# A change to a kernel

A Trainium2 kernel in raw Bass. Each change is traced through the code before it is run; then its result is given, and at the end why.

## The inputs

From the reference program:

~~~python
kernel_name = 'mk_rec_standalone_d1_rec_r8_21c91a'
~~~

The reference program's inputs, by name, type and shape:

~~~text
r_dense: float32 [512, 13]
r_sparse_idx: int32 [512, 26]
L0_rec_emb_tables: float32 [26, 12500, 64]
L0_rec_dw1: float32 [13, 64]
L0_rec_db1: float32 [64]
L0_rec_dw2: float32 [64, 64]
L0_rec_db2: float32 [64]
L0_rec_ow1: float32 [2079, 512]
L0_rec_ob1: float32 [512]
L0_rec_ow2: float32 [512, 256]
L0_rec_ob2: float32 [256]
L0_rec_ow3: float32 [256, 128]
L0_rec_ob3: float32 [128]
L0_rec_ow4: float32 [128, 1]
L0_rec_ob4: float32 [1]
~~~

## The kernel

This version passes the check below. Lines that stand in the diff are not repeated here, as marked.

~~~python
from contextlib import ExitStack
import concourse.bass as bass
from concourse import mybir
B = 512
NF = 26
V = 12500
D = 64
ND = 13
NE = NF + 1
H1, H2, H3 = 512, 256, 128
P = 128
TILES = B // P
LAST = TILES - 1
FIELD_CHUNKS = NF // 2
# ... lines 15 to 20 stand in the diff
DENSE_PLACE = SLOTS - 1
IDLE_PLACE = 2 * SLOTS - 1
# ... lines 23 to 39 stand in the diff
OW4 = OW3 + 2 * H3
OB2, OB3, OB4 = OW4 + 1, OW4 + 3, OW4 + 4
SMALL_COLS = OW4 + 5
F32 = mybir.dt.float32
I32 = mybir.dt.int32
ACT = mybir.ActivationFunctionType
ALU = mybir.AluOpType
def place(field):
    return EVEN_PLACE + field // 2 if field % 2 == 0 else ODD_PLACES[field // 2]
def build(nc, idx, tables, dense_pack, small_pack, w1, out):
    with ExitStack() as ctx:
        def sb(name, shape, dt=F32):
            return ctx.enter_context(nc.sbuf_tensor(name, shape, dt))
        def ps(name, shape):
            return ctx.enter_context(nc.psum_tensor(name, shape, F32))
        def sem(name):
            return ctx.enter_context(nc.semaphore(name))
        idx_raw = sb("idx_raw", [P, TILES, NF], I32)
        idx_wrap = sb("idx_wrap", [P, TILES, NF], I32)
# ... lines 59 to 73 stand in the diff
        y = sb("y", [1, B])
        ident = small[:, IDENT:IDENT + P]
        ow2 = small[:, OW2:OW2 + 4 * H2].rearrange("p (k n) -> p k n", k=4)
        ow3 = small[:, OW3:OW3 + 2 * H3].rearrange("p (k n) -> p k n", k=2)
# ... lines 78 to 85 stand in the diff
        idx_step = sem("idx_step")
        rows_ready = sem("rows_ready")
        rows_done = sem("rows_done")
        dense_in = sem("dense_in")
        small_in = sem("small_in")
# ... lines 91 to 104 stand in the diff
        acc_done = sem("acc_done")
        z1_done = sem("z1_done")
# ... lines 107 to 131 stand in the diff
            if g == 2:
                return bank.rearrange("p (h s b) -> p h s b", h=2, s=2)
            return bank.rearrange("p (c b) -> p c b", b=P)
# ... lines 135 to 151 stand in the diff
            sp.dma_start(idx_raw[:, 1:TILES, :], idx[:, 1:TILES, :]).then_inc(later_idx_in, 16)
# ... lines 153 to 163 stand in the diff
        def _(pool):
            nc.gpsimd.iota(table_base[:], pattern=[[0, TILES], [V, NF]], base=0,
                           channel_multiplier=0).then_inc(base_made, 1)
            pool.wait_ge(rows_ready, 1)
            for t in range(TILES):
                if t == 1:
# ... lines 170 to 183 stand in the diff
            nc.tensor.matmul(dense_mm1, dense_sb[0:ND, DENSE_W1:DENSE_W1 + D],
                             dense_sb[0:ND, DENSE_X:DENSE_X + B], start=True, stop=True).then_inc(dense_mm, 1)
            pe.wait_ge(dense_act, 1)
# ... lines 187 to 243 stand in the diff
                    pe.wait_ge(z1_done, t + step + 1)
# ... lines 245 to 311 stand in the diff
            act.dma_start(small[:], small_pack).then_inc(small_in, 16)
            act.wait_ge(dense_in, 16)
            act.wait_ge(dense_mm, 1)
# ... lines 315 to 370 stand in the diff
            def row_numbers(n, tiles, done):
                nc.vector.tensor_scalar(idx_wrap[:, tiles, :], idx_raw[:, tiles, :], 0, V, ALU.is_lt, ALU.mult) \
                  .then_inc(idx_step, 1)
                dve.wait_ge(idx_step, n + 1)
                nc.vector.scalar_tensor_tensor(idx_pos[:, tiles, :], idx_raw[:, tiles, :], -V,
                                               idx_wrap[:, tiles, :], ALU.max, ALU.add).then_inc(idx_step, 1)
                dve.wait_ge(idx_step, n + 2)
                dve.wait_ge(base_made, 1)
                nc.vector.scalar_tensor_tensor(rows[:, tiles, :], idx_pos[:, tiles, :], V - 1,
                                               table_base[:, tiles, :], ALU.min, ALU.add).then_inc(done, 1)
            row_numbers(0, slice(0, 1), rows_ready)
            dve.wait_ge(later_idx_in, 16)
# ... lines 383 to 432 stand in the diff
        return np.asarray(inputs[name])
    ow1 = given("L0_rec_ow1")
    w1 = np.zeros((P, CHUNKS, H1), ow1.dtype)
    fields = ow1[D:NE * D].reshape(FIELD_CHUNKS, P, H1)
    w1[:, 0:FIELD_CHUNKS] = fields.transpose(1, 0, 2)
    places = [DENSE_PLACE, *(place(s) for s in range(NF))]
    for g in range(1, NE):
# ... lines 440 to 448 stand in the diff
    dense_pack[:, DENSE_W2:DENSE_W2 + D] = given("L0_rec_dw2")
    dense_pack[:, DENSE_B1] = given("L0_rec_db1")
    dense_pack[:, DENSE_B2] = given("L0_rec_db2")
    small = np.zeros((P, SMALL_COLS), ow1.dtype)
    small[:, IDENT:IDENT + P] = np.eye(P, dtype=ow1.dtype)
    small[:, OW2:OW2 + 4 * H2] = given("L0_rec_ow2").reshape(4, P, H2).transpose(1, 0, 2).reshape(P, -1)
    small[:, OW3:OW3 + 2 * H3] = given("L0_rec_ow3").reshape(2, P, H3).transpose(1, 0, 2).reshape(P, -1)
    small[:, OW4:OW4 + 1] = given("L0_rec_ow4")
    small[:, OB2:OB2 + 2] = given("L0_rec_ob2").reshape(2, P).T
    small[:, OB3] = given("L0_rec_ob3")
    small[0, OB4] = given("L0_rec_ob4")[0]
    idx = given("r_sparse_idx").reshape(TILES, P, NF).transpose(1, 0, 2)
    return {
        "idx": np.ascontiguousarray(idx),
        "tables": given("L0_rec_emb_tables").reshape(NF * V, D),
        "dense_pack": dense_pack,
        "small_pack": small,
        "w1": w1,
    }
def kernel(**inputs):
    import concourse.bacc as bacc
    from concourse.bass_utils import run_bass_kernel_spmd
    nc = bacc.Bacc("TRN2", target_bir_lowering=False, num_devices=1)
    arrays = lay_out(inputs)
    args = [nc.dram_tensor(name, a.shape, mybir.dt.from_np(a.dtype), kind="ExternalInput").ap()
            for name, a in arrays.items()]
    out = nc.dram_tensor("out", (1, B), F32, kind="ExternalOutput").ap()
    build(nc, *args, out)
    got = run_bass_kernel_spmd(nc, [arrays], core_ids=[0])
    return got.results[0]["out"].reshape(B, 1)
~~~

## The check

Each version is built for the chip and then run in the instruction-level simulator with its race detector on. The run must end, and the outputs must be finite and agree with the reference within bounds. A version can fail by a data race, a semaphore race, a deadlock, NaN or inf, wrong values, a read of memory that it has not written, or a refusal by the build. The simulator fills memory that was never written with NaN and refuses most reads of bytes that still belong to an earlier tile.

## Change 1, to the kernel above

~~~diff
--- before.py
+++ after.py
@@ -15,6 +15,8 @@
 QUAD = 32
 GROUPS = [(0, 4), (4, 8), (8, 12), (12, 13)]
 NG = len(GROUPS)
+COLUMN_TILES = [0, 2]
+MATRIX_TILES = [1, 3]
 SLOTS = 7
 QUAD_SLOTS = [6, 6, 7, 7]
 PLACES = 4 * SLOTS
@@ -23,17 +25,37 @@
 EVEN_PLACE = 2 * SLOTS
 ODD_PLACES = [0, 1, 2, 3, 7, 8, 9, 10, 4, 5, 11, 12, 27]
 ONES_ROW = PLACES
-CHUNKS = FIELD_CHUNKS + SLOTS
+GROUP = P // 4
+HALF = GROUP // 2
+WHOLE_CHUNKS = 7
+def pair_steps():
+    steps, column = [], 0
+    for c in range(FIELD_CHUNKS):
+        for g, n in ([(2 * c, 2)] if c < WHOLE_CHUNKS else [(2 * c, 1), (2 * c + 1, 1)]):
+            steps.append((c, g, n, g + n, column))
+            column += n * (g + n)
+    return steps, column
+STEPS, COLUMNS = pair_steps()
+STEPS_UP_TO = [sum(1 for step in STEPS if step[0] <= c) for c in range(FIELD_CHUNKS)]
+PARTS = 3
+PART = (COLUMNS + PARTS - 1) // PARTS
+PRODUCT = max(n * rows for _, _, n, rows, _ in STEPS)
+PRODUCTS = 3
+SLOT_CHUNK = FIELD_CHUNKS
+COLUMN_CHUNK = SLOT_CHUNK + SLOTS
+CONST_CHUNK = COLUMN_CHUNK + PARTS
+CHUNKS = CONST_CHUNK + 1
 W_GROUP = 4
 W_GROUPS = CHUNKS // W_GROUP
-GROUP = P // 4
-HALF = GROUP // 2
-EARLY = LAST * P
-ECHOES = 3
-LAG = 2
+PACE = 192
+HELD_TILE = 2
+HOLDS = [7, 10]
+UNPACED_FROM = 18
 Z1_STEPS = [(0, 1), (1, 2), (2, 4)]
 K1 = H1 // P
 LAYER2_STEPS = [[(0, 0)], [(0, 1), (1, 0), (1, 1)], [(0, 2), (0, 3), (1, 2), (1, 3)]]
+ALL_OF_LAYER2 = [[(m, k) for m in range(2) for k in range(K1)]]
+PART_SAMPLES = [slice(0, 2 * P), slice(2 * P, 3 * P), slice(3 * P, 4 * P)]
 DENSE_X, DENSE_W1, DENSE_W2, DENSE_B1, DENSE_B2 = 0, B, B + D, B + 2 * D, B + 2 * D + 1
 DENSE_COLS = B + 2 * D + 2
 IDENT, OW2, OW3 = 0, P, P + 4 * H2
@@ -59,15 +81,20 @@
         idx_pos = sb("idx_pos", [P, TILES, NF], I32)
         table_base = sb("table_base", [P, TILES, NF], I32)
         rows = sb("rows", [P, TILES, NF], I32)
-        gathered = sb("gathered", [P, TILES, NF, D])
+        gathered = sb("gathered", [P, TILES, NE, D])
+        pace = sb("pace", [P, TILES * NF, PACE], mybir.dt.uint8)
         dense_sb = sb("dense_sb", [D, DENSE_COLS])
         small = sb("small", [P, SMALL_COLS])
         dense_h = sb("dense_h", [D, B])
-        dense_emb = sb("dense_emb", [D, B])
+        dense_emb = sb("dense_emb", [D + 1, B])
         w = sb("w", [P, CHUNKS, H1])
-        emb = sb("emb", [P, B, PLACES])
-        pairs = sb("pairs", [P, TILES, SLOTS, P])
-        z1 = sb("z1", [P, TILES, H1])
+        features = sb("features", [P, len(COLUMN_TILES), FIELD_CHUNKS, P])
+        product = sb("product", [P, PRODUCTS, PRODUCT, D])
+        columns = sb("columns", [P, len(COLUMN_TILES), COLUMNS])
+        columns_t = sb("columns_t", [PART, len(COLUMN_TILES), PARTS, P])
+        emb = sb("emb", [P, len(MATRIX_TILES) * P, PLACES])
+        pairs = sb("pairs", [P, len(MATRIX_TILES), SLOTS, P])
+        z1 = sb("z1", [P, 2, H1])
         z1t = sb("z1t", [P, K1, B])
         z2t = sb("z2t", [P, H2 // P, B])
         z3t = sb("z3t", [P, B])
@@ -78,8 +105,10 @@
         ow4 = small[:, OW4:OW4 + 1]
         turned = [ps(f"turned{i}", [P, 512]) for i in range(2)]
         inter = [ps(f"inter{i}", [P, 512]) for i in range(2)]
-        acc = [ps(f"acc{t}", [P, H1]) for t in range(TILES)]
+        acc = [ps(f"acc{i}", [P, H1]) for i in range(2)]
+        current = [ps(f"current{i}", [P, 512]) for i in range(2)]
         dense_mm1, dense_mm2 = inter[0][0:D, :], inter[1][0:D, :]
+        dense_turned = current[0][:, 0:len(COLUMN_TILES) * D]
         idx_in = sem("idx_in")
         later_idx_in = sem("later_idx_in")
         base_made = sem("base_made")
@@ -91,14 +120,22 @@
         w_in = [sem(f"w_in{i}") for i in range(W_GROUPS)]
         dense_mm = sem("dense_mm")
         dense_act = sem("dense_act")
+        dense_turn = sem("dense_turn")
+        dense_rows = sem("dense_rows")
         ones_set = sem("ones_set")
-        group_in = [[sem(f"group_in{t}_{g}") for g in range(NG)] for t in range(TILES)]
-        gathers_issued = sem("gathers_issued")
-        echo = sem("echo")
+        chunk_in = {t: [sem(f"chunk_in{t}_{c}") for c in range(FIELD_CHUNKS)] for t in COLUMN_TILES}
+        group_in = {t: [sem(f"group_in{t}_{g}") for g in range(NG)] for t in MATRIX_TILES}
+        gathers_held = sem("gathers_held")
         group_turned = sem("group_turned")
         kept_act = sem("kept_act")
         kept_dve = sem("kept_dve")
         dense_placed = sem("dense_placed")
+        current_set = sem("current_set")
+        multiplied = sem("multiplied")
+        summed = sem("summed")
+        columns_turn = sem("columns_turn")
+        columns_act = sem("columns_act")
+        columns_dve = sem("columns_dve")
         inter_done = sem("inter_done")
         moved_act = sem("moved_act")
         moved_dve = sem("moved_dve")
@@ -107,25 +144,30 @@
         z1_turn = sem("z1_turn")
         z1t_done = sem("z1t_done")
         z2_mm = sem("z2_mm")
-        z2_act = sem("z2_act")
-        z2_dve = sem("z2_dve")
+        z2_first = sem("z2_first")
+        z2_second = sem("z2_second")
         z3_mm = sem("z3_mm")
-        z3_act = sem("z3_act")
+        z3_done = sem("z3_done")
         y_mm = sem("y_mm")
         y_done = sem("y_done")
         y_out = sem("y_out")
         block = ctx.enter_context(nc.Block())
         def tile_of(t):
             return slice(t * P, (t + 1) * P)
+        def emb_tile(t):
+            i = MATRIX_TILES.index(t)
+            return slice(i * P, (i + 1) * P)
         def evens(t, g):
             c0, c1 = GROUPS[g]
-            return emb[:, tile_of(t), EVEN_PLACE + c0:EVEN_PLACE + c1].rearrange("p b c -> p c b")
+            if t in COLUMN_TILES:
+                return features[:, COLUMN_TILES.index(t), c0:c1, :]
+            return emb[:, emb_tile(t), EVEN_PLACE + c0:EVEN_PLACE + c1].rearrange("p b c -> p c b")
         def odds(t, g):
             c0, c1 = GROUPS[g]
             if g == 2:
-                return emb[0:D, tile_of(t), 0:2 * SLOTS].rearrange("p b (h s) -> p h s b", s=SLOTS)[:, :, 4:6, :]
+                return emb[0:D, emb_tile(t), 0:2 * SLOTS].rearrange("p b (h s) -> p h s b", s=SLOTS)[:, :, 4:6, :]
             first = ODD_PLACES[c0]
-            return emb[0:D, tile_of(t), first:first + c1 - c0].rearrange("p b c -> p c b")
+            return emb[0:D, emb_tile(t), first:first + c1 - c0].rearrange("p b c -> p c b")
         def turned_odds(g):
             c0, c1 = GROUPS[g]
             bank = turned[g % 2][D:P, 0:(c1 - c0) * P]
@@ -135,17 +177,30 @@
         def turned_all(g):
             c0, c1 = GROUPS[g]
             return turned[g % 2][:, 0:(c1 - c0) * P].rearrange("p (c b) -> p c b", b=P)
+        def two_rows(t, c):
+            return gathered[:, t, 1 + 2 * c:3 + 2 * c, :].rearrange("p f d -> p (f d)")
         def move(copy, t, k, quads):
+            i = MATRIX_TILES.index(t)
             for j in quads:
                 first = j * GROUP + k * HALF
                 for q in range(4):
                     top = QUAD_SLOTS[q]
                     src = inter[k][QUAD * j:QUAD * j + PLACES, 0:HALF * PLACES] \
                         .rearrange("p (n g) -> p g n", g=PLACES)[:, SLOTS * q:SLOTS * q + top, :]
-                    last = copy(pairs[QUAD * q:QUAD * q + PLACES, t, 0:top, first:first + HALF], src)
+                    last = copy(pairs[QUAD * q:QUAD * q + PLACES, i, 0:top, first:first + HALF], src)
             return last
+        def column_part(k):
+            return slice(k * PART, min((k + 1) * PART, COLUMNS))
+        def columns_turned(k):
+            part = column_part(k)
+            return inter[0][0:part.stop - part.start, k * P:(k + 1) * P]
         def z1_bank(t, step):
-            return (inter[0], inter[1], turned[0])[step] if t == LAST else acc[t]
+            return (inter[0], inter[1], turned[0])[step] if t == LAST else acc[t % 2]
+        z2_banks = [[inter[1][:, 0:2 * P], inter[1][:, 2 * P:4 * P]],
+                    [acc[0][:, 0:P], acc[0][:, P:2 * P]],
+                    [current[0][:, 0:P], current[1][:, 0:P]]]
+        z3_banks = [inter[1][:, 0:2 * P], acc[0][:, 2 * P:3 * P], turned[1][:, 0:P]]
+        y_banks = [inter[1][0:1, 2 * P:4 * P], acc[0][0:1, 3 * P:4 * P], inter[0][0:1, 0:P]]
         @block.sync
         def _(sp):
             sp.dma_start(idx_raw[:, 0:1, :], idx[:, 0:1, :]).then_inc(idx_in, 16)
@@ -153,11 +208,7 @@
             for g in range(W_GROUPS):
                 groups = slice(g * W_GROUP, (g + 1) * W_GROUP)
                 sp.dma_start(w[:, groups, :], w1[:, groups, :]).then_inc(w_in[g], 16)
-            for n in range(TILES * NF - LAG):
-                sp.wait_ge(gathers_issued, n + 1)
-                for _ in range(ECHOES):
-                    sp.sem_inc(echo, 1)
-            sp.wait_ge(y_done, 2)
+            sp.wait_ge(y_done, 3)
             sp.dma_start(out, y[:]).then_inc(y_out, 16)
             sp.wait_ge(y_out, 16)
         @block.gpsimd
@@ -170,14 +221,17 @@
                     pool.wait_ge(rows_done, 1)
                 for g, (c0, c1) in enumerate(GROUPS):
                     for s in range(2 * c0, 2 * c1):
-                        n = t * NF + s
-                        if n >= LAG:
-                            pool.wait_ge(echo, ECHOES * (n - LAG + 1))
+                        held = t == HELD_TILE and s in HOLDS
+                        landed = chunk_in[t][s // 2] if t in COLUMN_TILES else group_in[t][g]
                         pool.indirect_dma_start(
-                            out=gathered[:, t, s, :], out_offset=None, in_=tables,
+                            out=gathered[:, t, 1 + s, :], out_offset=None, in_=tables,
                             in_offset=bass.IndirectOffsetOnAxis(ap=rows[:, t, s:s + 1], axis=0),
-                            engine_sem=gathers_issued,
-                        ).then_inc(group_in[t][g], 16)
+                            engine_sem=gathers_held if held else None,
+                        ).then_inc(landed, 16)
+                        if held:
+                            pool.wait_ge(inter_done, HOLDS.index(s) + 1)
+                        elif t < LAST or s < UNPACED_FROM:
+                            nc.gpsimd.memset(pace[:, t * NF + s, :], 0)
         @block.tensor
         def _(pe):
             pe.wait_ge(dense_in, 16)
@@ -187,57 +241,96 @@
             nc.tensor.matmul(dense_mm2, dense_sb[:, DENSE_W2:DENSE_W2 + D],
                              dense_h[:], start=True, stop=True).then_inc(dense_mm, 1)
             pe.wait_ge(small_in, 16)
+            pe.wait_ge(dense_act, 2)
+            for i, t in enumerate(COLUMN_TILES):
+                mm = nc.tensor.transpose(dense_turned[:, i * D:(i + 1) * D], dense_emb[0:D, tile_of(t)],
+                                         ident[0:D, 0:D])
+            mm.then_inc(dense_turn, 1)
             def turn(t, g):
                 c0, c1 = GROUPS[g]
-                pe.wait_ge(group_in[t][g], 2 * (c1 - c0) * 16)
+                if t in COLUMN_TILES:
+                    for c in range(c0, c1):
+                        pe.wait_ge(chunk_in[t][c], 2 * 16)
+                else:
+                    pe.wait_ge(group_in[t][g], 2 * (c1 - c0) * 16)
                 if g >= 2:
                     kept(t, g - 2)
                 elif t:
                     kept(t - 1, g + 2)
                 for c in range(c0, c1):
-                    mm = nc.tensor.transpose(turned[g % 2][:, (c - c0) * P:(c - c0 + 1) * P],
-                                             gathered[:, t, 2 * c:2 * c + 2, :].rearrange("p f d -> p (f d)"), ident)
+                    mm = nc.tensor.transpose(turned[g % 2][:, (c - c0) * P:(c - c0 + 1) * P], two_rows(t, c), ident)
                 if t == LAST and g == NG - 1:
-                    moved(t - 1)
-                    mm = nc.tensor.transpose(inter[0][:, 0:P],
-                                             gathered[:, t, 2 * c0:2 * c0 + 2, :].rearrange("p f d -> p (f d)"), ident)
+                    pe.wait_ge(columns_dve, 1)
+                    mm = nc.tensor.transpose(inter[0][:, 0:P], two_rows(t, c0), ident)
                 mm.then_inc(group_turned, 1)
             def kept(t, g):
-                pe.wait_ge(kept_dve if g % 2 else kept_act, t * 2 + g // 2 + 1)
+                pe.wait_ge(kept_act, t * NG + g + 1)
                 if t == LAST and g == NG - 1:
-                    pe.wait_ge(kept_act, t * 2 + 3)
+                    pe.wait_ge(kept_dve, 1)
             def field_products(t, g, chunks=None):
                 if t == 0:
                     pe.wait_ge(w_in[g], 16)
                 kept(t, g)
                 for c in range(*(chunks or GROUPS[g])):
-                    nc.tensor.matmul(acc[t][:], emb[:, tile_of(t), place(2 * c)], w[:, c, :],
-                                     start=(c == 0), stop=False)
+                    stationary = features[:, COLUMN_TILES.index(t), c, :] if t in COLUMN_TILES \
+                        else emb[:, emb_tile(t), place(2 * c)]
+                    nc.tensor.matmul(acc[t % 2][:], stationary, w[:, c, :], start=(c == 0), stop=False)
+            def dense_product(t):
+                if t == 0:
+                    pe.wait_ge(ones_set, 3)
+                    pe.wait_ge(w_in[CONST_CHUNK // W_GROUP], 16)
+                nc.tensor.matmul(acc[t % 2][:], dense_emb[:, tile_of(t)], w[0:D + 1, CONST_CHUNK, :],
+                                 start=False, stop=False)
             def interactions(t, k):
                 if k == 0:
-                    if t == 0:
-                        pe.wait_ge(dense_placed, 1)
-                    kept(t, 2)
+                    pe.wait_ge(dense_placed, 1)
                     kept(t, 3)
-                    if t:
-                        moved(t - 1)
+                    if t == 1:
+                        pe.wait_ge(columns_act, 1)
+                    else:
+                        pe.wait_ge(columns_dve, 1)
+                if t == LAST and k == 1:
+                    pe.wait_ge(y_done, 1)
+                if t < LAST:
+                    pe.wait_ge(gathers_held, k + 1)
                 for n in range(HALF):
                     for j in range(4):
-                        b = t * P + j * GROUP + k * HALF + n
+                        b = emb_tile(t).start + j * GROUP + k * HALF + n
                         mm = nc.tensor.matmul(inter[k][QUAD * j:QUAD * j + PLACES, n * PLACES:(n + 1) * PLACES],
                                               emb[0:D, b, :], emb[0:D, b, :], start=True, stop=True)
                 mm.then_inc(inter_done, 1)
-            def moved(t):
-                pe.wait_ge(moved_act, t + 1)
-                pe.wait_ge(moved_dve, t + 1)
             def pair_product(t):
+                if t == 1:
+                    for g in range(SLOT_CHUNK // W_GROUP, (COLUMN_CHUNK - 1) // W_GROUP + 1):
+                        pe.wait_ge(w_in[g], 16)
+                pe.wait_ge(moved_act, MATRIX_TILES.index(t) + 1)
+                if t == LAST:
+                    pe.wait_ge(moved_dve, 1)
+                for s in range(SLOTS):
+                    mm = nc.tensor.matmul(acc[t % 2][:], pairs[:, MATRIX_TILES.index(t), s, :], w[:, SLOT_CHUNK + s, :],
+                                          start=False, stop=(s == SLOTS - 1))
+                mm.then_inc(acc_done, 1)
+            def columns_to_rows(t):
+                i = COLUMN_TILES.index(t)
+                pe.wait_ge(summed, (i + 1) * len(STEPS))
+                if t > 1:
+                    pe.wait_ge(moved_act, 1)
+                for k in range(PARTS):
+                    mm = nc.tensor.transpose(columns_turned(k), columns[:, i, column_part(k)], ident)
+                mm.then_inc(columns_turn, 1)
+            def column_product(t):
+                i = COLUMN_TILES.index(t)
                 if t == 0:
-                    pe.wait_ge(w_in[W_GROUPS - 2], 16)
-                    pe.wait_ge(w_in[W_GROUPS - 1], 16)
-                moved(t)
-                for s in range(SLOTS):
-                    mm = nc.tensor.matmul(acc[t][:], pairs[:, t, s, :], w[:, FIELD_CHUNKS + s, :],
-                                          start=False, stop=(s == SLOTS - 1))
+                    pe.wait_ge(w_in[COLUMN_CHUNK // W_GROUP], 16)
+                    pe.wait_ge(w_in[(CONST_CHUNK - 1) // W_GROUP], 16)
+                    pe.wait_ge(columns_act, 1)
+                else:
+                    pe.wait_ge(columns_dve, 1)
+                for k in range(PARTS):
+                    part = column_part(k)
+                    size = part.stop - part.start
+                    mm = nc.tensor.matmul(acc[t % 2][:], columns_t[0:size, i, k, :], w[0:size, COLUMN_CHUNK + k, :],
+                                          start=False, stop=(k == PARTS - 1))
                 mm.then_inc(acc_done, 1)
             def z1_to_features(t, steps):
                 for step, (k0, k1) in enumerate(steps):
@@ -245,67 +338,78 @@
                     bank = z1_bank(t, step)
                     for k in range(k0, k1):
                         mm = nc.tensor.transpose(bank[:, k * P:(k + 1) * P],
-                                                 z1[:, t, k * P:(k + 1) * P], ident)
+                                                 z1[:, t % 2, k * P:(k + 1) * P], ident)
                     mm.then_inc(z1_turn, 1)
-            def layer2(samples, done, steps, banks):
-                n = samples.stop - samples.start
+            def layer2(part, done, steps, banks):
+                samples = PART_SAMPLES[part]
                 for step, products in enumerate(steps):
                     pe.wait_ge(z1t_done, done + step + 1)
                     for m, k in products:
-                        mm = nc.tensor.matmul(banks[m][:, 0:n], ow2[:, k, m * P:(m + 1) * P],
+                        mm = nc.tensor.matmul(banks[m], ow2[:, k, m * P:(m + 1) * P],
                                               z1t[:, k, samples], start=(k == 0), stop=(k == K1 - 1))
                         if k == K1 - 1:
                             mm.then_inc(z2_mm, 1)
-            def layer3(samples, part, bank):
-                n = samples.stop - samples.start
-                pe.wait_ge(z2_act, part + 1)
-                nc.tensor.matmul(bank[:, 0:n], ow3[:, 0, :], z2t[:, 0, samples], start=True, stop=False)
-                pe.wait_ge(z2_dve, part + 1)
-                nc.tensor.matmul(bank[:, 0:n], ow3[:, 1, :], z2t[:, 1, samples], start=False, stop=True) \
-                  .then_inc(z3_mm, 1)
-            def layer4(samples, part, bank):
-                n = samples.stop - samples.start
-                pe.wait_ge(z3_act, part + 1)
-                nc.tensor.matmul(bank[0:1, 0:n], ow4, z3t[:, samples], start=True, stop=True).then_inc(y_mm, 1)
-            early, late = slice(0, EARLY), slice(EARLY, B)
+            def layer3(part, bank):
+                samples = PART_SAMPLES[part]
+                pe.wait_ge(z2_first, part + 1)
+                nc.tensor.matmul(bank, ow3[:, 0, :], z2t[:, 0, samples], start=True, stop=False)
+                pe.wait_ge(z2_second, part + 1)
+                nc.tensor.matmul(bank, ow3[:, 1, :], z2t[:, 1, samples], start=False, stop=True).then_inc(z3_mm, 1)
+            def layer4(part, bank):
+                pe.wait_ge(z3_done, part + 1)
+                nc.tensor.matmul(bank, ow4, z3t[:, PART_SAMPLES[part]], start=True, stop=True).then_inc(y_mm, 1)
             at_once = [(0, K1)]
-            for t in range(TILES):
-                if t:
-                    interactions(t - 1, 0)
-                turn(t, 0)
-                if t:
-                    interactions(t - 1, 1)
-                field_products(t, 0)
-                if t:
-                    pair_product(t - 1)
-                    z1_to_features(t - 1, at_once)
-                turn(t, 1)
-                if t < LAST:
-                    field_products(t, 1)
-                    turn(t, 2)
-                    field_products(t, 2)
-                    turn(t, 3)
-                    field_products(t, 3)
-            layer2(early, LAST - 1, [[(m, k) for m in range(2) for k in range(K1)]], (acc[0], acc[1]))
-            c0, c1 = GROUPS[1]
-            field_products(LAST, 1, (c0, c0 + 1))
-            layer3(early, 0, acc[2])
-            field_products(LAST, 1, (c0 + 1, c0 + 3))
-            turn(LAST, 2)
-            layer4(early, 0, acc[0])
-            field_products(LAST, 1, (c0 + 3, c1))
-            turn(LAST, 3)
+            for g in range(NG):
+                turn(0, g)
+                field_products(0, g)
+            dense_product(0)
+            for g in range(2):
+                turn(1, g)
+                field_products(1, g)
+            turn(1, 2)
+            columns_to_rows(0)
+            field_products(1, 2)
+            column_product(0)
+            turn(1, 3)
+            z1_to_features(0, at_once)
+            field_products(1, 3)
+            interactions(1, 0)
+            turn(2, 0)
+            interactions(1, 1)
+            pe.wait_ge(z1t_done, 1)
+            field_products(2, 0)
+            pair_product(1)
+            z1_to_features(1, at_once)
+            for g in range(1, NG):
+                turn(2, g)
+                field_products(2, g)
+            dense_product(2)
+            turn(3, 0)
+            layer2(0, 1, ALL_OF_LAYER2, z2_banks[0])
+            field_products(3, 0)
+            layer3(0, z3_banks[0])
+            columns_to_rows(2)
+            turn(3, 1)
+            column_product(2)
+            layer4(0, y_banks[0])
+            field_products(3, 1)
+            z1_to_features(2, at_once)
+            turn(3, 2)
+            layer2(1, 2, ALL_OF_LAYER2, z2_banks[1])
+            turn(3, 3)
             c0, c1 = GROUPS[2]
-            interactions(LAST, 0)
-            field_products(LAST, 2, (c0, c0 + 2))
-            interactions(LAST, 1)
-            field_products(LAST, 2, (c0 + 2, c1))
-            field_products(LAST, 3)
-            pair_product(LAST)
+            interactions(3, 0)
+            field_products(3, 2, (c0, c0 + 2))
+            layer3(1, z3_banks[1])
+            interactions(3, 1)
+            field_products(3, 2, (c0 + 2, c1))
+            layer4(1, y_banks[1])
+            field_products(3, 3)
+            pair_product(3)
             z1_to_features(LAST, Z1_STEPS)
-            layer2(late, LAST, LAYER2_STEPS, (acc[1], acc[2]))
-            layer3(late, 1, turned[1])
-            layer4(late, 1, inter[0])
+            layer2(2, LAST, LAYER2_STEPS, z2_banks[2])
+            layer3(2, z3_banks[2])
+            layer4(2, y_banks[2])
         @block.scalar
         def _(act):
             act.dma_start(dense_sb[:], dense_pack).then_inc(dense_in, 16)
@@ -315,56 +419,85 @@
             nc.scalar.activation(dense_h[:], dense_mm1, ACT.Relu,
                                  bias=dense_sb[:, DENSE_B1:DENSE_B1 + 1]).then_inc(dense_act, 1)
             act.wait_ge(dense_mm, 2)
-            nc.scalar.activation(dense_emb[:], dense_mm2, ACT.Relu,
+            nc.scalar.activation(dense_emb[0:D, :], dense_mm2, ACT.Relu,
                                  bias=dense_sb[:, DENSE_B2:DENSE_B2 + 1]).then_inc(dense_act, 1)
             act.wait_ge(small_in, 16)
+            act.wait_ge(dense_turn, 1)
+            nc.scalar.activation(gathered[:, 0:LAST:2, 0, :], dense_turned.rearrange("p (t d) -> p t d", d=D),
+                                 ACT.Copy).then_inc(dense_rows, 1)
             def keep(t, g):
                 act.wait_ge(group_turned, t * NG + g + 1)
-                nc.scalar.activation(evens(t, g), turned_all(g), ACT.Copy)
-                nc.scalar.activation(odds(t, g), turned_odds(g), ACT.Copy).then_inc(kept_act, 1)
-            def moves(t, k):
-                act.wait_ge(inter_done, t * 2 + k + 1)
-                last = move(lambda dst, src: nc.scalar.activation(dst, src, ACT.Copy), t, k, (0, 1))
+                last = nc.scalar.activation(evens(t, g), turned_all(g), ACT.Copy)
+                if t in MATRIX_TILES:
+                    last = nc.scalar.activation(odds(t, g), turned_odds(g), ACT.Copy)
+                last.then_inc(kept_act, 1)
+            def keep_columns(t):
+                act.wait_ge(columns_turn, 1)
+                for k in range(PARTS):
+                    size = column_part(k).stop - column_part(k).start
+                    last = nc.scalar.activation(columns_t[0:size, 0, k, :], columns_turned(k), ACT.Copy)
+                last.then_inc(columns_act, 1)
+            def moves(t, k, quads):
+                act.wait_ge(inter_done, MATRIX_TILES.index(t) * 2 + k + 1)
+                last = move(lambda dst, src: nc.scalar.activation(dst, src, ACT.Copy), t, k, quads)
                 if k == 1:
                     last.then_inc(moved_act, 1)
             def z1_relu(t, steps):
                 act.wait_ge(acc_done, t + 1)
+                if t == LAST:
+                    act.wait_ge(z1_turn, 2)
                 for k0, k1 in steps:
-                    nc.scalar.activation(z1[:, t, k0 * P:k1 * P], acc[t][:, k0 * P:k1 * P], ACT.Relu).then_inc(z1_done, 1)
-            def z2_relu(samples, part, bank):
-                act.wait_ge(z2_mm, part * 2 + 1)
-                nc.scalar.activation(z2t[:, 0, samples], bank[:, 0:samples.stop - samples.start], ACT.Relu,
-                                     bias=small[:, OB2:OB2 + 1]).then_inc(z2_act, 1)
-            def z3_relu(samples, part, bank):
+                    nc.scalar.activation(z1[:, t % 2, k0 * P:k1 * P], acc[t % 2][:, k0 * P:k1 * P], ACT.Relu) \
+                      .then_inc(z1_done, 1)
+            def z1_features(t):
+                act.wait_ge(z1_turn, t + 1)
+                nc.scalar.activation(z1t[:, :, tile_of(t)], z1_bank(t, 0)[:].rearrange("p (k b) -> p k b", b=P),
+                                     ACT.Copy).then_inc(z1t_done, 1)
+            def z2_relu(part, m):
+                act.wait_ge(z2_mm, part * 2 + m + 1)
+                nc.scalar.activation(z2t[:, m, PART_SAMPLES[part]], z2_banks[part][m], ACT.Relu,
+                                     bias=small[:, OB2 + m:OB2 + m + 1]).then_inc(z2_second if m else z2_first, 1)
+            def z3_relu(part):
                 act.wait_ge(z3_mm, part + 1)
-                nc.scalar.activation(z3t[:, samples], bank[:, 0:samples.stop - samples.start], ACT.Relu,
-                                     bias=small[:, OB3:OB3 + 1]).then_inc(z3_act, 1)
+                nc.scalar.activation(z3t[:, PART_SAMPLES[part]], z3_banks[part], ACT.Relu,
+                                     bias=small[:, OB3:OB3 + 1]).then_inc(z3_done, 1)
             act.wait_ge(ones_set, 2)
             act.wait_ge(dense_act, 2)
-            nc.scalar.activation(emb[0:D, :, DENSE_PLACE], dense_emb[:], ACT.Copy)
-            nc.scalar.activation(pairs[0:D, :, SLOTS - 1, :], dense_emb[:].rearrange("p (t b) -> p t b", b=P),
+            nc.scalar.activation(emb[0:D, :, DENSE_PLACE].rearrange("p (t b) -> p t b", b=P),
+                                 dense_emb[0:D, :].rearrange("p (i t b) -> p i t b", t=2, b=P)[:, :, 1, :], ACT.Copy)
+            nc.scalar.activation(pairs[0:D, :, SLOTS - 1, :],
+                                 dense_emb[0:D, :].rearrange("p (i t b) -> p i t b", t=2, b=P)[:, :, 1, :],
                                  ACT.Copy).then_inc(dense_placed, 1)
-            early, late = slice(0, EARLY), slice(EARLY, B)
             at_once = [(0, K1)]
-            for t in range(TILES):
-                if t:
-                    moves(t - 1, 0)
-                keep(t, 0)
-                if t:
-                    moves(t - 1, 1)
-                    z1_relu(t - 1, at_once)
-                if t == LAST:
-                    z2_relu(early, 0, acc[0])
-                    z3_relu(early, 0, acc[2])
-                keep(t, 2)
+            for g in range(NG):
+                keep(0, g)
+            for g in range(3):
+                keep(1, g)
+            keep_columns(0)
+            z1_relu(0, at_once)
+            keep(1, 3)
+            z1_features(0)
+            moves(1, 0, range(4))
+            keep(2, 0)
+            moves(1, 1, range(4))
+            z1_relu(1, at_once)
+            z1_features(1)
+            for g in range(1, NG):
+                keep(2, g)
+            z2_relu(0, 0)
+            z2_relu(0, 1)
+            keep(3, 0)
+            z3_relu(0)
+            keep(3, 1)
+            keep(3, 2)
             act.wait_ge(group_turned, TILES * NG)
             nc.scalar.activation(odds(LAST, NG - 1), inter[0][D:P, 0:P].rearrange("p (c b) -> p c b", b=P), ACT.Copy) \
               .then_inc(kept_act, 1)
-            moves(LAST, 0)
-            moves(LAST, 1)
+            moves(3, 0, (0, 1))
+            moves(3, 1, (0, 1))
             z1_relu(LAST, Z1_STEPS)
-            z2_relu(late, 1, acc[1])
-            z3_relu(late, 1, turned[1])
+            z2_relu(2, 0)
+            z3_relu(2)
         @block.vector
         def _(dve):
             dve.wait_ge(idx_in, 16)
@@ -383,50 +516,94 @@
             row_numbers(2, slice(1, TILES), rows_done)
             nc.vector.memset(pairs[:], 1.0).then_inc(ones_set, 1)
             nc.vector.memset(emb[:, :, IDLE_PLACE], 0.0).then_inc(ones_set, 1)
+            nc.vector.memset(dense_emb[D:D + 1, :], 1.0).then_inc(ones_set, 1)
             dve.wait_ge(small_in, 16)
-            def keep(t, g):
-                dve.wait_ge(group_turned, t * NG + g + 1)
-                nc.vector.tensor_copy(evens(t, g), turned_all(g))
-                nc.vector.tensor_copy(odds(t, g), turned_odds(g)).then_inc(kept_dve, 1)
+            def pair_columns(t):
+                i = COLUMN_TILES.index(t)
+                dve.wait_ge(dense_rows, 1)
+                for n, (c, g, fields, rows_before, column) in enumerate(STEPS):
+                    number = i * len(STEPS) + n
+                    bank = current[c % 2]
+                    if n == 0 or STEPS[n - 1][0] < c:
+                        dve.wait_ge(chunk_in[t][c], 2 * 16)
+                        if c >= 2:
+                            dve.wait_ge(multiplied, i * len(STEPS) + STEPS_UP_TO[c - 2])
+                        elif i:
+                            dve.wait_ge(multiplied, i * len(STEPS))
+                        nc.vector.tensor_copy(bank[:, 0:2 * D], two_rows(t, c)).then_inc(current_set, 1)
+                    if n:
+                        pair_sums(t, n - 1)
+                    if number >= PRODUCTS:
+                        dve.wait_ge(summed, number - PRODUCTS + 1)
+                    dve.wait_ge(current_set, i * FIELD_CHUNKS + c + 1)
+                    first = g - 2 * c
+                    shape = [P, fields, rows_before, D]
+                    nc.vector.tensor_tensor(
+                        product[:, number % PRODUCTS, 0:fields * rows_before, :].rearrange("p (g f) d -> p g f d", g=fields),
+                        gathered[:, t, 0:rows_before, :].unsqueeze(1).broadcast_to(shape),
+                        bank[:, first * D:(first + fields) * D].rearrange("p (g d) -> p g d", d=D)
+                        .unsqueeze(2).broadcast_to(shape),
+                        ALU.mult).then_inc(multiplied, 1)
+                pair_sums(t, len(STEPS) - 1)
+            def pair_sums(t, n):
+                i = COLUMN_TILES.index(t)
+                number = i * len(STEPS) + n
+                _, _, fields, rows_before, column = STEPS[n]
+                size = fields * rows_before
+                dve.wait_ge(multiplied, number + 1)
+                nc.vector.tensor_reduce(columns[:, i, column:column + size], product[:, number % PRODUCTS, 0:size, :],
+                                        mybir.AxisListType.X, ALU.add).then_inc(summed, 1)
+            def keep_columns(t):
+                dve.wait_ge(columns_turn, 2)
+                for k in range(PARTS):
+                    size = column_part(k).stop - column_part(k).start
+                    last = nc.vector.tensor_copy(columns_t[0:size, 1, k, :], columns_turned(k))
+                last.then_inc(columns_dve, 1)
             def moves(t, k):
-                dve.wait_ge(inter_done, t * 2 + k + 1)
+                dve.wait_ge(inter_done, MATRIX_TILES.index(t) * 2 + k + 1)
                 last = move(nc.vector.tensor_copy, t, k, (2, 3))
                 if k == 1:
                     last.then_inc(moved_dve, 1)
+            def z1_relu(t):
+                dve.wait_ge(acc_done, t + 1)
+                nc.vector.tensor_scalar(z1[:, t % 2, :], acc[t % 2][:], 0.0, None, ALU.max).then_inc(z1_done, 1)
             def z1_features(t, steps):
                 for step, (k0, k1) in enumerate(steps):
                     dve.wait_ge(z1_turn, t + step + 1)
                     nc.vector.tensor_copy(z1t[:, k0:k1, tile_of(t)],
                                           z1_bank(t, step)[:, k0 * P:k1 * P].rearrange("p (k b) -> p k b", b=P)) \
                       .then_inc(z1t_done, 1)
-            def z2_relu(samples, part, bank):
-                dve.wait_ge(z2_mm, part * 2 + 2)
-                nc.vector.tensor_scalar(z2t[:, 1, samples], bank[:, 0:samples.stop - samples.start],
-                                        small[:, OB2 + 1:OB2 + 2], 0.0, ALU.add, ALU.max).then_inc(z2_dve, 1)
-            def outputs(samples, part, bank):
+            def z2_relu(part, m):
+                dve.wait_ge(z2_mm, part * 2 + m + 1)
+                nc.vector.tensor_scalar(z2t[:, m, PART_SAMPLES[part]], z2_banks[part][m],
+                                        small[:, OB2 + m:OB2 + m + 1], 0.0, ALU.add, ALU.max) \
+                  .then_inc(z2_second if m else z2_first, 1)
+            def z3_relu(part):
+                dve.wait_ge(z3_mm, part + 1)
+                nc.vector.tensor_scalar(z3t[:, PART_SAMPLES[part]], z3_banks[part],
+                                        small[:, OB3:OB3 + 1], 0.0, ALU.add, ALU.max).then_inc(z3_done, 1)
+            def outputs(part):
                 dve.wait_ge(y_mm, part + 1)
-                nc.vector.tensor_scalar(y[:, samples], bank[0:1, 0:samples.stop - samples.start],
-                                        small[0:1, OB4:OB4 + 1], None, ALU.add).then_inc(y_done, 1)
-            early, late = slice(0, EARLY), slice(EARLY, B)
+                nc.vector.tensor_scalar(y[:, PART_SAMPLES[part]], y_banks[part], small[0:1, OB4:OB4 + 1], None,
+                                        ALU.add).then_inc(y_done, 1)
             at_once = [(0, K1)]
-            for t in range(TILES):
-                if t:
-                    moves(t - 1, 0)
-                    moves(t - 1, 1)
-                    z1_features(t - 1, at_once)
-                keep(t, 1)
-                if t == LAST:
-                    z2_relu(early, 0, acc[1])
-                    outputs(early, 0, acc[0])
-                if t < LAST:
-                    keep(t, 3)
+            for t in COLUMN_TILES:
+                pair_columns(t)
+            keep_columns(2)
+            z1_relu(2)
+            outputs(0)
+            z1_features(2, at_once)
+            z2_relu(1, 0)
+            z2_relu(1, 1)
             dve.wait_ge(group_turned, TILES * NG)
             nc.vector.tensor_copy(evens(LAST, NG - 1), turned_all(NG - 1)).then_inc(kept_dve, 1)
-            moves(LAST, 0)
-            moves(LAST, 1)
+            z3_relu(1)
+            moves(3, 0)
+            outputs(1)
+            moves(3, 1)
             z1_features(LAST, Z1_STEPS)
-            z2_relu(late, 1, acc[2])
-            outputs(late, 1, inter[0])
+            z2_relu(2, 1)
+            outputs(2)
 def lay_out(inputs):
     import numpy as np
     def given(name):
@@ -440,9 +617,17 @@
         q, slot = divmod(places[g], SLOTS)
         for f in range(g):
             pair = NE * D + f * NE - f * (f + 1) // 2 + g - f - 1
-            w1[QUAD * q + places[f], FIELD_CHUNKS + slot] = ow1[pair]
-    w1[0:D, CHUNKS - 1] = ow1[0:D]
-    w1[ONES_ROW, FIELD_CHUNKS] = given("L0_rec_ob1")
+            w1[QUAD * q + places[f], SLOT_CHUNK + slot] = ow1[pair]
+    w1[0:D, SLOT_CHUNK + SLOTS - 1] = ow1[0:D]
+    w1[ONES_ROW, SLOT_CHUNK] = given("L0_rec_ob1")
+    for _, first, n, rows, column in STEPS:
+        for i in range(n):
+            for f in range(first + i + 1):
+                pair = NE * D + f * NE - f * (f + 1) // 2 + first + i - f
+                part, row = divmod(column + i * rows + f, PART)
+                w1[row, COLUMN_CHUNK + part] = ow1[pair]
+    w1[0:D, CONST_CHUNK] = ow1[0:D]
+    w1[D, CONST_CHUNK] = given("L0_rec_ob1")
     dense_pack = np.zeros((D, DENSE_COLS), ow1.dtype)
     dense_pack[0:ND, DENSE_X:DENSE_X + B] = given("r_dense").T
     dense_pack[0:ND, DENSE_W1:DENSE_W1 + D] = given("L0_rec_dw1")
~~~

### Trace

1. Hunks in order.
 - Constants: `COLUMN_TILES`/`MATRIX_TILES`, `STEPS`, `PART`, and a wider `w` (24 chunks).
 - SBUF: `gathered` gains row 0 for dense. `pace`, `features`, `product`, `columns` and `columns_t` are new. `emb`, `pairs` and `z1` shrink, and `dense_emb` gains a row.
 - PSUM: `acc` goes from 4 to 2 banks and `current` adds 2.
 - Semaphores: `chunk_in`, `gathers_held`, `current_set`, `multiplied`, `summed`, `columns_*`, `z2_first/second`, `z3_done`.
 - Helpers: `z1_bank`, `z2_banks`, `z3_banks`, `y_banks`.
 - SP: the echo loop goes, and `y_done` becomes 3.
 - Pool: pacing memsets and two holds.
 - PE, ACT and DVE: reordered, with a new column path on DVE.
 - `lay_out`: new weight rows.

2. Sizes. For c=0..6, n·rows = 4c+4, which sums to 112. For c=7..12, single steps of 15..26 rows sum to 246. `COLUMNS`=358, `PART`=120 (120, 120, 118), 19 steps, `PRODUCT`=28. `CHUNKS`=13+7+3+1=24, six groups of 4.

3. SBUF bytes per partition: index buffers 2080, gathered 27648, pace 19968, dense_sb 2568, small 5652, dense_h and dense_emb 4096, w 49152, features 13312, product 21504, columns 2864, columns_t 3072, emb 28672, pairs 7168, z1 4096, z1t 8192, z2t 4096, z3t 2048, y 2048. The sum is 208236. The Trainium skill's SBUF page gives 224 less 16 KiB, or about 208 KiB; about 4,500 remain. PSUM is 2+2+2+2 = 8 banks, exactly full.

4. Do the column weights match? In step c=1, g=2, n=2, rows=4: i=0 is field 2 (feature 3) with rows 0..3, and the layout fills f 0..2 at `column+f`, so the product with itself has weight zero. i=1 is feature 4 with f 0..3. `first + i - f` equals feature−f−1. Last step: g=25, 26 rows, f 0..25. Correct.

5. DVE column loop. The `product` slot at number 3 waits `summed`≥1, and `pair_sums` for step 2 is issued before that wait. Bank reuse at c=2 waits `multiplied`≥`STEPS_UP_TO[0]`=1; at c=12 it waits `STEPS_UP_TO[10]`=15; tile 2's first banks wait 19. Rows 0..2c+1 are covered by `chunk_in` waits at 32 (two DMAs, the full total) and by `dense_rows`. The multiply has one PSUM input, three free dims, and both operands on partition 0. `current[0]` first holds the dense transpose, but `dve.wait_ge(dense_rows, 1)` precedes the overwrite.

6. Could the Pool holds deadlock? At t=2, s=7 it issues the gather, then waits `inter_done`≥1. PE's `interactions(1, 0)` waits `gathers_held`≥1, which that gather supplies. `turn(2, 0)` needs chunks 0..3, fields 0..7, all issued by then. s=10 supplies the second count, and `inter_done` 2 frees Pool. ACT's `moves(1,0)`, `keep(2,0)`, `moves(1,1)` match PE's order. No cycle. The `pace` slots are distinct and never read.

7. The kept counts. All `keep` calls are on ACT: `kept_act` reaches 4 per tile, with the 16th from the final `odds`, and `kept_dve` reaches 1, from the final `evens` on DVE. `turn(3,3)` waits `columns_dve` before overwriting `inter[0]`. The two readers after `group_turned` 16 use different banks, `turned[1]` and `inter[0]`.

8. `acc` reuse. `field_products(2,0)` follows `pe.wait_ge(z1t_done, 1)`, after ACT has read `acc[0]`. `field_products(3,0)` follows layer2(0)'s wait for `z1t_done`≥2. Then `z1` slot 0 at t=2: DVE waits `acc_done` 3, a PE matmul issued after the transposes of tile 0, and the skill says MATMULs complete in program order.

9. Semaphores shared by ACT and DVE: `z1_done`, `z1t_done`, `z2_first`, `z2_second`, `z3_done`. DVE's third `z1_done` follows `acc_done` 3, which PE signals only after waiting `z1_done`≥2. `z2_mm` 3 follows layer3(0)'s waits on both z2 semaphores. `z3_done` 2 needs `z3_mm` 2, after layer4(0). Each handover passes through PE, so no ambiguous count was found.

10. Layer 2, part 0. The banks are `[inter[1][:, 0:2 * P], inter[1][:, 2 * P:4 * P]]`: m=0 is columns 0..255 and m=1 is columns 256..511 of one 2 KiB bank. With `ALL_OF_LAYER2`, PE issues m=0, k=0..3, increments `z2_mm` to 1 on the fourth, then goes straight to m=1, k=0..3 with no wait. ACT executes `act.wait_ge(z2_mm, part * 2 + m + 1)`, which is ≥1 for m=0, and reads `z2_banks[0][0]`. Does anything hold ACT until `z2_mm`=2? No: that value is only waited for by `z2_relu(0, 1)`, which comes after. Does anything hold PE? `layer3(0)` waits `z2_first`, but only after m=1 is issued.

11. Timing of that overlap. ACT has finished `keep(2, 3)` before PE passes `field_products(2, 3)`, so ACT is idle at its wait when `z2_mm` becomes 1. It then reads `inter[1]` on all 128 partitions while four 256-column matmuls write the same bank and quadrants. The PSUM page of the Trainium skill says a TensorE write and a ScalarE read of one bank × quadrant collide even at disjoint columns, and that the hardware does not arbitrate.

12. Part 1 repeats it: `acc[0][:, 0:P]` and `acc[0][:, P:2 * P]`. DVE's `z2_relu(1, 0)` waits `z2_mm`≥3 while PE writes m=1 into `acc[0]`. Part 2 uses `current[0]` and `current[1]`, two banks, so it is clear. The removed form had `(acc[0], acc[1])` for the early part, so this collision is new.

13. Is the arithmetic of the shared bank sound? The m=1 `start` clears written-bits over the bank, but the m=0 group is complete by then and its data stays. No wrong sum arises from the flags.

14. Remaining banks. `z3_banks[0]` follows both z2 reads. `y_banks[0]` in `inter[1]` is guarded by `z3_done` and by `pe.wait_ge(y_done, 1)` before `interactions(3, 1)`. `moves` at tile 3 splits quadrants 0,1 and 2,3 between ACT and DVE. `z3_banks[1]` and `y_banks[1]` wait for the earlier `acc[0]` readers. The final `y_done` is 3, all from DVE.

15. Forecast: counts, space, weights and progress hold. The one unordered pair is the z2 read of half a bank while PE writes the other half, met first at `z2_relu(0, 0)` and again at `z2_relu(1, 0)`. The bytes are disjoint, so the doubt is whether the check reports by bank. The check is expected to report a PSUM bank conflict.

Verdict before the run: it fails with a data race (chance of passing: 35 in 100).

### Result

The version failed with a data race.

~~~text
PsumBankConflict: PSUM bank conflict (core 0): Activation READ(inter1) and the earlier PE WRITE(inter1) both use PSUM bank 3, partitions 0-31, and nothing orders them: the earlier instruction is PE instruction #245 and engine Activation is only synchronized with PE instructions through #241.
Prior Instruction I-802 :  PE Matmult out=[dt.float32@inter1_set+256:[[512, 128], [1, 256]]] in=[dt.float32@z1t_set+1536:[[2048, 128], [1, 256]], dt.float32@small_set+1024:[[1413, 128], [1, 128]]] start_tensor_calc=False stop_tensor_calc=True tile_size=(128, 128) tile_position=(0, 0)  update:S[z2_mm]++1
Current Instruction I-1131 : ACT Activation wait:S[z2_mm]>=1 out=[dt.float32@z2t_set:[[1024, 128], [1, 256]]] in=[dt.float32@inter1_set:[[512, 128], [1, 256]], dt.float32@small_set+1409:[[1413, 128], [1, 1]], 1, 0] func=ActivationFunctionType.Relu  update:S[z2_first]++1
~~~

## Trying a fix

Steps 10 to 12 found it: I-802 writes inter1+256 while I-1131, released by z2_mm>=1, reads inter1; part 1 repeats it in acc[0]. Both reads need the second group's count. Conversely, layer3's first matmul waits only for z2_first, while z2_relu(part, 1) may read that bank.

~~~diff
--- before.py
+++ after.py
@@ -353,4 +353,6 @@
                 samples = PART_SAMPLES[part]
                 pe.wait_ge(z2_first, part + 1)
+                if part < 2:
+                    pe.wait_ge(z2_second, part + 1)
                 nc.tensor.matmul(bank, ow3[:, 0, :], z2t[:, 0, samples], start=True, stop=False)
                 pe.wait_ge(z2_second, part + 1)
@@ -455,5 +457,5 @@
                                      ACT.Copy).then_inc(z1t_done, 1)
             def z2_relu(part, m):
-                act.wait_ge(z2_mm, part * 2 + m + 1)
+                act.wait_ge(z2_mm, part * 2 + (2 if part < 2 else m + 1))
                 nc.scalar.activation(z2t[:, m, PART_SAMPLES[part]], z2_banks[part][m], ACT.Relu,
                                      bias=small[:, OB2 + m:OB2 + m + 1]).then_inc(z2_second if m else z2_first, 1)
@@ -575,5 +577,5 @@
                       .then_inc(z1t_done, 1)
             def z2_relu(part, m):
-                dve.wait_ge(z2_mm, part * 2 + m + 1)
+                dve.wait_ge(z2_mm, part * 2 + (2 if part < 2 else m + 1))
                 nc.vector.tensor_scalar(z2t[:, m, PART_SAMPLES[part]], z2_banks[part][m],
                                         small[:, OB2 + m:OB2 + m + 1], 0.0, ALU.add, ALU.max) \
~~~

Parts 0 and 1 now read a z2 bank only after both groups, at z2_mm 2 and 4, and layer3 writes it only after both reads. PE issues both groups before waiting for either reader, so no cycle arises. Part 2 uses separate banks and keeps its counts. No space is added. The remaining risk is a later conflict in the reordered tail that the first stop hid. Chance of passing: 85 in 100.

The patched version passed the check.

The run confirms that the `z2_mm` thresholds cure the conflict; the patched version was not run on a chip. The patch gives up overlapping the m=0 read with the m=1 matmuls. "`z2_relu(part, 1)` may read that bank" is false: `field_products(3, 0)` waits `kept_act`≥13, raised after `z2_relu(0, 1)`, and `interactions(3, 0)` waits `kept_dve`≥1, raised after `z2_relu(1, 1)`. The added `z2_second` wait orders nothing new, and no run tested it alone.

## Why change 1 failed

The rule is that a TensorE write and another engine's access to one PSUM bank and quadrant need an order between them, even at disjoint columns; the message and the PSUM page both give it. For its early part the earlier kernel used separate banks, `(acc[0], acc[1])`, with `acc[2]` for layer 3. On a chip (not run), that page measures an error and wrong read data for such a pair.

The trace in hindsight. The forecast was right. Steps 10 and 11 decided it, with the engines, bank and wait that the message prints.

Step 14 holds, though it does not show why: the waits on `kept_act` and `kept_dve` order the second z2 read before the first `ow3` matmul. Step 15's "The one unordered pair", met at parts 0 and 1, therefore stands.

The part 1 race of step 12 was not run in isolation; the patched version orders it as well. The result settles step 15's doubt: the check reports by bank and partitions, although the bytes are disjoint.

To carry over. When a change packs two matmul outputs into halves of one PSUM bank, check that each read of either half by another engine is ordered against every TensorE write to that bank and quadrant, the writes to the other half included. Either side may come first: the read may wait for the write, as in the patch, or the write may wait for the read. The order may come from a wait of its own or from an earlier one.
